# A change to a kernel

A Trainium2 kernel in raw Bass. Each change is traced through the code before it is run; then its result is given, and at the end why.

## The inputs

The reference program's inputs, by name, type and shape:

~~~text
x: float32 [4, 1024, 512]
cond_1024: float32 [4, 512]
itok_BxS_2_50255: int32 [4, 1024]
L0_cond_Wq1: float32 [512, 512]
L0_cond_bq1: float32 [512]
L0_cond_Wq2: float32 [512, 512]
L0_cond_bq2: float32 [512]
L0_cond_Wk1: float32 [512, 512]
L0_cond_bk1: float32 [512]
L0_cond_Wk2: float32 [512, 512]
L0_cond_bk2: float32 [512]
L0_cond_Wv: float32 [1024, 512]
L0_cond_bv: float32 [512]
L0_cond_alpha: float32 []
L1_cond_time_maa_k: float32 [512]
L1_cond_time_maa_r: float32 [512]
L1_cond_w_recept: float32 [512, 512]
L1_cond_w_key: float32 [16, 512, 1024]
L1_cond_w_value: float32 [16, 1024, 512]
~~~

## The kernel

This version passes the check below. Parts that the changes do not touch are left out, as marked.

~~~python
from contextlib import ExitStack
import concourse.bass as bass
from concourse import mybir
F32 = mybir.dt.float32
F32R = mybir.dt.float32r
I32 = mybir.dt.int32
U32 = mybir.dt.uint32
ACT = mybir.ActivationFunctionType
ALU = mybir.AluOpType
AX = mybir.AxisListType
P = 128
HASH_PRIME = 5099
MIN_CAPACITY = 4
def build(nc, A):
    B, S, D = A["x"].shape
    E, _, F = A["w_key"].shape
    N = B * S
    CAP = max(MIN_CAPACITY, N // E)
    DC = D // P
    J = S // P
    JH = J // 2
    SH = S // 2
    FC = F // P
    CT = CAP // P
    NT = B * J
    SCALE = 1.0 / float(D) ** 0.5
    RAW = 4
    UNITS = 8
    KU = UNITS // 2
    RES = 4
    assert (D, J, FC, CT, E) == (512, 8, 8, 2, 16)
    xk_dram = nc.dram_tensor("xk_slots", (2 * N, D), F32, kind="Internal").ap()
    y_dram = nc.dram_tensor("y_slots", (N + 1, D), F32, kind="Internal").ap()
    shift_dram = nc.dram_tensor("shifted", (B, P + 1, D), F32, kind="Internal").ap()
    crow_dram = nc.dram_tensor("cond_rows", (B, D), F32, kind="Internal").ap()
# ... lines 36 to 39 left out
    with ExitStack() as ctx:
        def sem(name):
            return ctx.enter_context(nc.semaphore(name))
        def alloc(stack):
            return lambda name, shape, dt: stack.enter_context(nc.sbuf_tensor(name, shape, dt))
# ... lines 45 to 116 left out
        with ExitStack() as room:
# ... lines 118 to 121 left out
            with ExitStack() as inner:
                sbf = alloc(inner)
                xrT_hi = sbf("xrT_hi", [P, 2, D], F32R)
                xrT_lo = sbf("xrT_lo", [P, 2, D], F32R)
            with ExitStack() as inner:
                wr_raw = alloc(inner)("wr_raw", [P, DC, D], F32)
            xe_hi = sbm("xe_hi", [P, DC, CAP], F32R)
# ... lines 129 to 131 left out
            xrow = sbm("xrow", [P, CT, D], F32)
            with ExitStack() as inner:
                xr = alloc(inner)("xr", [P, 2, D], F32)
            relu = sbm("relu", [P, 2, CAP], F32)
            hsq = sbm("hsq", [P, 2, CAP], F32)
# ... lines 137 to 139 left out
            gate_early = sbm("gate_early", [P, 3, D], F32)
        with ExitStack() as room:
            sbf = alloc(room)
            y_got = sbf("y_got", [P, J, D], F32)
            res = sbf("res", [P, RES, D], F32)
            gate = sbf("gate", [P, J, D], F32)
        ps = ctx.enter_context(nc.psum_tensor("ps", [P, 8, 512], F32))
# ... lines 147 to 149 left out
        def tr_bank(n):
            return ps[:, 2 + n % 3, :]
        def out_bank(n):
            return ps[:, 6 + n % 2, :]
        ld_wq, ld_wk, ld_x, ld_wv2, ld_wv1 = (sem(n) for n in ("ld_wq", "ld_wk", "ld_x", "ld_wv2", "ld_wv1"))
        ld_tok, ld_small, ld_x1, ld_brow, ld_wr, ld_before = (
            sem(n) for n in ("ld_tok", "ld_small", "ld_x1", "ld_brow", "ld_wr", "ld_before"))
        ld_raw = [sem(f"ld_raw{i}") for i in range(RAW)]
        ld_xrow = sem("ld_xrow")
        consts_ok, own_ok, tot_ok, earlier_done, index_ok = (
            sem(n) for n in ("consts_ok", "own_ok", "tot_ok", "earlier_done", "index_ok"))
        misc_done, misc_ok = sem("misc_done"), sem("misc_ok")
        mean_ok, wv_hi_ok, wv_lo_ok, crow_ok, crow_stored = (
            sem(n) for n in ("mean_ok", "wv_hi_ok", "wv_lo_ok", "crow_ok", "crow_stored"))
        zeroed, zero_row, cond_rows = sem("zeroed"), sem("zero_row"), sem("cond_rows")
        tr_done, tr_hi, tr_lo = sem("tr_done"), sem("tr_hi"), sem("tr_lo")
        out_done, out_hi, out_free = sem("out_done"), sem("out_hi"), sem("out_free")
        s_done, max_done, exp_done = sem("s_done"), sem("max_done"), sem("exp_done")
        row_done, row_ok, x1_ok = sem("row_done"), sem("row_ok"), sem("x1_ok")
        shift_out, shift_in = sem("shift_out"), sem("shift_in")
        scattered = [sem(f"scattered{i}") for i in range(2)]
        t_done, t_hi, t_lo = sem("t_done"), sem("t_hi"), sem("t_lo")
        v_used, w_hi, w_lo = sem("v_used"), sem("w_hi"), sem("w_lo")
        h_done, relu_ok, h_hi_ok, h_lo_ok = sem("h_done"), sem("relu_ok"), sem("h_hi_ok"), sem("h_lo_ok")
        y_done, y_copied = sem("y_done"), sem("y_copied")
        y_stored = [sem(f"y_stored{i}") for i in range(CT)]
        xr_ok, g_t_done, g_t_hi, g_t_lo = sem("xr_ok"), sem("g_t_done"), sem("g_t_hi"), sem("g_t_lo")
        g_done, gate_ok, res_ok = sem("g_done"), sem("gate_ok"), sem("res_ok")
        y_here = [sem(f"y_here{i}") for i in range(J)]
        stored = [sem(f"stored{i}") for i in range(RES)]
        settled = sem("settled")
        dve_chain, pool_chain = sem("dve_chain"), sem("pool_chain")
        inv_ok, xr_sub, xr_mul = sem("inv_ok"), sem("xr_sub"), sem("xr_mul")
        vsum_step, xk_step, idx_copied, hsq_ok, scaled, scaled_even = (
            sem(n) for n in ("vsum_step", "xk_step", "idx_copied", "hsq_ok", "scaled", "scaled_even"))
        TR0, OUT0, HI0 = 8, 6, 4
        def TR(b, k):
            return TR0 + (8 + 2 * J) * b + k
        def OUT(b, k):
            return OUT0 + 24 * b + k
        def PV(b, i):
            return OUT(b, 12 + i if i < 3 else 16 + i)
        def HI(b, k):
            return HI0 + 16 * b + k
        def W(e, u):
            return UNITS * e + u
        def MT(e, g):
            return DC + 2 * e + g
        def half(p):
            return 1 - p
        def query(i):
            return (i + JH) % J
        EARLY = 3
        def gate_tile(b, k):
            return k if not isinstance(b, int) or b else (1, 2, 3, 0, 4, 5, 6, 7)[k]
        def gate_at(b, k):
            return gate_early[:, k, :] if isinstance(b, int) and b == 0 and k < EARLY else gate[:, k, :]
        def tile(b, j):
            return x1[:, bass.ds((b * J + j) * D, D)]
        def batch_of(view, b):
            return view[b] if isinstance(b, int) else view[bass.ds(b, 1)].rearrange("a p n -> (a p) n")
        block = ctx.enter_context(nc.Block())
        @block.sync
        def _(sp):
            x_in_flat = x_in[:].rearrange("p j d -> p (j d)")
            sp.dma_start(wq_raw[:], A["Wq2"].rearrange("(c p) e -> p c e", p=P)).then_inc(ld_wq, 16)
            sp.dma_start(wk_raw[:], A["Wk2"].rearrange("(c p) e -> p c e", p=P)).then_inc(ld_wk, 16)
            sp.dma_start(x_in_flat, x_v[0][:, half(0) * JH * D:(half(0) + 1) * JH * D]).then_inc(ld_x, 16)
            sp.dma_start(wv1_raw[:], A["Wv"][0:D, :].rearrange("(c p) e -> p c e", p=P)).then_inc(ld_wv1, 16)
            def load_half(b, p, after):
                h = half(p)
                sp.wait_ge(tr_done, after + 1)
                sp.dma_start(x_in_flat, batch_of(x_v, b)[:, h * JH * D:(h + 1) * JH * D]).then_inc(ld_x, 16)
            def load_residual(b):
                sp.dma_start(x1[:, bass.ds(b * J * D, J * D)], batch_of(x_v, b)).then_inc(ld_x1, 16)
            def load_row(b):
                sp.dma_start(b_row[:], crow_dram[bass.ds(b, 1), :].partition_broadcast(P)).then_inc(ld_brow, 16)
            load_half(0, 1, TR(0, 3))
            sp.dma_start(wv2_raw[:], A["Wv"][D:2 * D, :].rearrange("(c p) e -> p c e", p=P)).then_inc(ld_wv2, 16)
            sp.wait_ge(crow_ok, 1)
# ... lines 230 to 236 left out
            sp.dma_start(xk_dram[0:N, :].rearrange("(p r) d -> p r d", p=P),
                         dx[:].unsqueeze(1).broadcast_to((P, N // P, D))).then_inc(zeroed, 16)
            def batch_loads(b, last):
                load_half(b, 1, TR(b, 3))
                if not last:
                    load_half(b + 1, 0, TR(b, 7))
                sp.wait_ge(ld_x1, 16 * b)
                load_residual(b)
                sp.wait_ge(x1_ok, J * b)
                load_row(b)
            with sp.Fori(1, B - 1) as b:
                batch_loads(b, False)
            batch_loads(B - 1, True)
            def load_unit(e, u):
                if u < KU:
                    src = wkey_v[bass.ds(e, 1), :, :, u * CAP:(u + 1) * CAP].rearrange("a p c f -> (a p) c f")
                    dst = w_raw[:, u % RAW, :].rearrange("p (c f) -> p c f", c=DC)
                else:
                    v = 2 * (u - KU)
                    src = wval_v[bass.ds(e, 1), :, v:v + 2, :].rearrange("a p k d -> (a p) k d")
                    dst = w_raw[:, u % RAW, :].rearrange("p (k d) -> p k d", k=2)
                sp.dma_start(dst, src).then_inc(ld_raw[u % RAW], 16)
            def load_rows(e):
                sp.dma_start(xrow[:], xk_dram[bass.ds(e * CAP, CAP), :].rearrange("(t p) d -> p t d", p=P)
                             ).then_inc(ld_xrow, 16)
            sp.wait_ge(out_done, OUT(B - 1, 18) + 1)
            for u in range(RAW):
                load_unit(0, u)
            sp.wait_ge(tr_done, TR(B - 1, 23) + 1)
            sp.dma_start(wr_raw[:], A["w_recept"].rearrange("(c p) d -> p c d", p=P)).then_inc(ld_wr, 16)
            for q in scattered:
                sp.wait_ge(q, 16 * NT // 2)
            load_rows(0)
            def load_before(b):
                sp.dma_start(x_before[:], batch_of(shift_dram[:, 0:P, :], b)).then_inc(ld_before, 16)
            load_before(0)
            def expert_loads(e, first, last):
                for u in range(RAW if first else 0, UNITS):
                    sp.wait_ge(w_lo, W(e, u) - RAW + 1)
                    load_unit(e, u)
                if not last:
                    sp.wait_ge(t_done, MT(e, 1) + 1)
                    load_rows(e + 1)
            expert_loads(0, True, False)
            with sp.Fori(1, E - 1) as e:
                expert_loads(e, False, False)
            expert_loads(E - 1, False, True)
            def batch_results(b, last):
                for k in range(J):
                    j = gate_tile(b, k)
                    sp.wait_ge(res_ok, b * J + k + 1)
                    sp.dma_start(batch_of(out_v, b)[:, j * D:(j + 1) * D], res[:, k % RES, :]
                                 ).then_inc(stored[k % RES], 16)
                    if j == 0 and not last:
                        load_before(b + 1)
            batch_results(0, False)
            with sp.Fori(1, B - 1) as b:
                batch_results(b, False)
            batch_results(B - 1, True)
            for q in stored:
                sp.wait_ge(q, 16 * NT // RES)
        @block.scalar
        def _(act):
            def hi(out, in_, done, bias=0.0, scale=1.0, func=ACT.Copy):
                nc.scalar.activation(out, in_, func, bias=bias, scale=scale).then_inc(done, 1)
            def tr_split(n, out):
                act.wait_ge(tr_done, n + 1)
                hi(out, tr_bank(n), tr_hi)
            act.dma_start(tok[:].rearrange("p (b j) -> p b j", b=B),
                          A["tok"].rearrange("b (p j) -> p b j", p=P)).then_inc(ld_tok, 16)
            for dst, src in ((bq4[:], A["bq2"].rearrange("(c p) -> c p", p=P)),
                             (cond4[:], A["cond"]),
                             (bv4[:], A["bv"].rearrange("(a d) -> a d", a=1).partition_broadcast(B)),
                             (alpha[:], A["alpha"].rearrange("(a d) -> a d", a=1).partition_broadcast(P)),
                             (mk_row[:], A["mk"].rearrange("(a d) -> a d", a=1).partition_broadcast(P)),
                             (mr_row[:], A["mr"].rearrange("(a d) -> a d", a=1).partition_broadcast(P))):
                act.dma_start(dst, src).then_inc(ld_small, 16)
            for k in range(2 * DC):
                tr_split(k, (wqT_hi, wkT_hi)[k // DC][:, k % DC, :])
            def x_split(b, p):
                h = half(p)
                for c in range(DC):
                    act.wait_ge(tr_done, TR(b, DC * p + c) + 1)
                    hi(xT_hi[:, c, h * SH:(h + 1) * SH], tr_bank(TR0 + DC * p + c), tr_hi)
# ... lines 321 to 328 left out
            def z_split(b, k0):
                for c in range(DC):
                    act.wait_ge(out_done, OUT(b, k0 + c) + 1)
                    hi(z_hi[:, c, :], out_bank(OUT0 + k0 + c), out_hi, bias=u_col[:, c, 0:1], func=ACT.Identity)
            def batch(b, first):
                if not first:
                    x_split(b, 0)
                x_split(b, 1)
# ... lines 337 to 343 left out
                for i in range(J):
# ... lines 345 to 347 left out
                    if i == 0:
                        for j in range(J):
                            act.wait_ge(out_done, OUT(b, DC + j) + 1)
                            if j == 0:
                                act.wait_ge(vsum_step, (2 * J - 1) * b)
                                if first:
                                    act.wait_ge(crow_stored, 16)
                            hi(v_hi[:, j, :], out_bank(OUT0 + DC + j), out_hi)
                    for g in range(2):
                        act.wait_ge(tr_done, TR(b, 8 + 2 * i + g) + 1)
                        hi(pT_hi[:, JH * g:JH * (g + 1), :].rearrange("p a n -> p (a n)"),
                           tr_bank(TR0 + 8 + 2 * i + g), tr_hi)
                    if i == JH - 1:
                        z_split(b, 15)
            batch(0, True)
            with act.Fori(1, B) as b:
                batch(b, False)
            def unit_split(e, u, first):
                act.wait_ge(ld_raw[u % RAW], 16 * (2 * e + u // RAW + 1))
                if first:
                    act.wait_ge(tr_done, TR(B - 1, 23) + 1)
                else:
                    if u < KU:
                        act.wait_ge(h_done, FC * (e - 1) + 2 * u + 2)
                    elif u < UNITS - 1:
                        act.wait_ge(v_used, (KU - 1) * (e - 1) + u - KU + 1)
                    else:
                        act.wait_ge(y_done, CT * e)
                hi(wu_hi[:, u, :], w_raw[:, u % RAW, :], w_hi)
            def rows_split(e):
                for g in range(2):
                    act.wait_ge(t_done, MT(e, g) + 1)
                    hi(xe_hi[:, 2 * g:2 * g + 2, :].rearrange("p a n -> p (a n)"), ps[:, g, :], t_hi)
            def copy_y_half(e, t):
                act.wait_ge(y_done, CT * e + t + 1)
                act.wait_ge(y_stored[t], 16 * e)
                nc.scalar.activation(y_out[:, t, :], ps[:, 6 + t, :], ACT.Copy).then_inc(y_copied, 1)
            def copy_y(e):
                for t in range(CT):
                    copy_y_half(e, t)
            def hidden(e, first):
                for f in range(FC):
                    act.wait_ge(h_done, FC * e + f + 1)
                    if not (first and f < 2):
                        act.wait_ge(h_lo_ok, FC * e + f - 1)
                    nc.scalar.activation(relu[:, f % 2, :], ps[:, 2 + f % 4, 0:CAP], ACT.Relu).then_inc(relu_ok, 1)
                    act.wait_ge(relu_ok, FC * e + f + 1)
                    nc.scalar.activation(h_hi[:, f, :], relu[:, f % 2, :], ACT.Square).then_inc(h_hi_ok, 1)
                    if f % 2:
                        unit_split(e, KU + f // 2, first)
            def gate_split(n, k, first):
                act.wait_ge(g_t_done, n + 1)
                if not (first and k < 2):
                    act.wait_ge(g_done, n - 1)
                hi(xrT_hi[:, k % 2, :], ps[:, k % 2, :], g_t_hi)
            def sigmoid(b, k, first):
                n = b * J + k
                act.wait_ge(g_done, n + 1)
                if not first:
                    act.wait_ge(res_ok, n - J + 1)
                nc.scalar.activation(gate_at(b, k), ps[:, 6 + k % 2, :], ACT.Sigmoid).then_inc(gate_ok, 1)
            for u in range(KU):
                unit_split(0, u, True)
            act.wait_ge(vsum_step, (2 * J - 1) * B)
            for g in range(DC):
                act.wait_ge(t_done, g + 1)
                hi(wrT_hi[:, g, :], ps[:, g % 2, :], t_hi)
            gate_split(0, 0, True)
            for k in range(1, EARLY):
                gate_split(k, k, True)
                sigmoid(0, k - 1, True)
            sigmoid(0, EARLY - 1, True)
            rows_split(0)
            hidden(0, True)
            with act.Fori(1, E) as e:
                rows_split(e)
                for u in range(KU):
                    unit_split(e, u, False)
                copy_y(e - 1)
                hidden(e, False)
            copy_y_half(E - 1, 0)
            gate_split(EARLY, EARLY, True)
            copy_y_half(E - 1, 1)
            for k in range(EARLY + 1, J):
                gate_split(k, k, True)
                sigmoid(0, k - 1, True)
            with act.Fori(1, B) as b:
                for k in range(J):
                    gate_split(b * J + k, k, False)
                    if k:
                        sigmoid(b, k - 1, False)
                    else:
                        sigmoid(b - 1, J - 1, False)
            sigmoid(B - 1, J - 1, False)
        @block.vector
        def _(dve):
            chain = [0]
            def link(op):
                chain[0] += 1
                op.then_inc(dve_chain, 1)
                dve.wait_ge(dve_chain, chain[0])
            tt, ts, stt = nc.vector.tensor_tensor, nc.vector.tensor_scalar, nc.vector.scalar_tensor_tensor
            def lo(out, in_, hi_part, done):
                tt(out, in_, hi_part.bitcast(F32), ALU.subtract).then_inc(done, 1)
            for k in range(2 * DC):
                dve.wait_ge(tr_hi, k + 1)
                lo((wqT_lo, wkT_lo)[k // DC][:, k % DC, :], tr_bank(k), (wqT_hi, wkT_hi)[k // DC][:, k % DC, :], tr_lo)
            def x_split(b, p):
                h = half(p)
                for c in range(DC):
                    dve.wait_ge(tr_hi, TR(b, DC * p + c) + 1)
                    lo(xT_lo[:, c, h * SH:(h + 1) * SH], tr_bank(TR0 + DC * p + c),
                       xT_hi[:, c, h * SH:(h + 1) * SH], tr_lo)
            x_split(0, 0)
            dve.wait_ge(misc_ok, 1)
            for k in range(2):
                tt(bq_lo[:, :, k], misc_ps[:, 0:DC], bq_hi[:, :, k].bitcast(F32), ALU.subtract)
            nc.vector.tensor_copy(condT[:].rearrange("p c b -> p (c b)"), misc_ps[:, DC:DC + DC * B]
                                  ).then_inc(misc_ok, 1)
            dve.wait_ge(ld_small, 16 * 6)
            dve.wait_ge(consts_ok, 1)
            link(ts(rest[:], alpha[:], -1.0, 1.0, ALU.mult, ALU.add))
            ts(mean_w[:], mean_w[:], alpha[:], None, ALU.mult).then_inc(mean_ok, 1)
            dve.wait_ge(ld_tok, 16)
            link(ts(e_int[:], tok[:], E - 1, None, ALU.bitwise_and))
            link(ts(tok[:], e_int[:], float(HASH_PRIME % E), None, ALU.mult))
            link(ts(e_int[:], tok[:], E - 1, None, ALU.bitwise_and))
            link(nc.vector.tensor_copy(e_f[:], e_int[:]))
# ... lines 476 to 481 left out
            for b in range(1, B - 1):
                link(tt(earlier[:, b, :], earlier[:, b - 1, :], tot[:, b - 1, :], ALU.add))
            tt(earlier[:, B - 1, :], earlier[:, B - 2, :], tot[:, B - 2, :], ALU.add).then_inc(tot_ok, 1)
            for k in range(DC):
                dve.wait_ge(out_hi, k + 1)
                stt(m_lo[:, k, :], out_bank(k), SCALE, m_hi[:, k, :].bitcast(F32), ALU.mult, ALU.subtract
                    ).then_inc(out_free, 1)
            dve.wait_ge(out_done, 5)
            ts(u_col[:].rearrange("p c k -> p (c k)"), out_bank(4)[:, 0:2 * DC], SCALE, None, ALU.mult
               ).then_inc(out_free, 1)
            dve.wait_ge(out_done, 6)
            tt(crow4[:], out_bank(5)[0:B, :], bv4[:], ALU.add).then_inc(out_free, 1)
            dve.wait_ge(out_free, 6)
            ts(crow4[:], crow4[:], rest[0:B, :], None, ALU.mult).then_inc(crow_ok, 1)
            def token_slots():
                dve.wait_ge(earlier_done, 1)
                link(nc.vector.tensor_copy(rank[:, :, 0, :], row_ps[:, 0:B * E].rearrange("p (b e) -> p b e", b=B)))
                for j in range(1, J):
                    link(tt(rank[:, :, j, :], rank[:, :, j - 1, :], onehot[:, :, j - 1, :], ALU.add))
                rank_f = rank[:].rearrange("p b j e -> p (b j e)")
                link(tt(rank_f, rank_f, onehot[:].rearrange("p b j e -> p (b j e)"), ALU.mult))
# ... lines 503 to 513 left out
            def pv_evacuate(b, i):
                dve.wait_ge(out_done, PV(b, i) + 1)
                dve.wait_ge(ld_x1, 16 * (b + 1))
                dve.wait_ge(inv_ok, b * J + i + 1)
                row = tile(b, query(i))
                stt(row, out_bank(PV(0, i)), row_inv[:, i:i + 1], row, ALU.mult, ALU.add
                    ).then_inc(out_free, 1)
            def z_split(b, k0, h0):
                for c in range(DC):
                    dve.wait_ge(out_hi, HI(b, h0 + c) + 1)
                    stt(z_lo[:, c, :], out_bank(OUT0 + k0 + c), u_col[:, c, 0:1], z_hi[:, c, :].bitcast(F32),
                        ALU.add, ALU.subtract).then_inc(out_free, 1)
            def batch(b, first):
# ... lines 527 to 535 left out
                for i in range(J):
# ... lines 537 to 545 left out
                    if i == 3:
                        dve.wait_ge(row_done, b + 1)
                        dve.wait_ge(ld_brow, 16 * (b + 1))
                        tt(b_row[:], row_ps, b_row[:], ALU.add).then_inc(row_ok, 1)
                    dve.wait_ge(exp_done, b * J + i + 1)
                    nc.vector.reciprocal(row_inv[:, i:i + 1], row_sum[:, i:i + 1]).then_inc(inv_ok, 1)
                    for g in range(2):
                        dve.wait_ge(tr_hi, TR(b, 8 + 2 * i + g) + 1)
                        lo(pT_lo[:, JH * g:JH * (g + 1), :].rearrange("p a n -> p (a n)"),
                           tr_bank(TR0 + 8 + 2 * i + g),
                           pT_hi[:, JH * g:JH * (g + 1), :].rearrange("p a n -> p (a n)"), tr_lo)
                    if first and i == 0:
                        token_slots()
                    if i == JH - 1:
                        z_split(b, 15, 12)
            batch(0, True)
            with dve.Fori(1, B) as b:
                batch(b, False)
            def unit_split(e, u):
                dve.wait_ge(w_hi, W(e, u) + 1)
                lo(wu_lo[:, u, :], w_raw[:, u % RAW, :], wu_hi[:, u, :], w_lo)
            def rows_split(e):
                for g in range(2):
                    dve.wait_ge(t_hi, MT(e, g) + 1)
                    lo(xe_lo[:, 2 * g:2 * g + 2, :].rearrange("p a n -> p (a n)"), ps[:, g, :],
                       xe_hi[:, 2 * g:2 * g + 2, :].rearrange("p a n -> p (a n)"), t_lo)
            def shifted_rows(b, k, rows):
                n, j = b * J + k, gate_tile(b, k)
                if j == 0:
                    dve.wait_ge(ld_before, 16 * (b + 1))
                before = x_before[:] if j == 0 else tile(b, j - 1)
                row = rows[:, k % 2, :]
                tt(row, before, tile(b, j), ALU.subtract).then_inc(xr_sub, 1)
                dve.wait_ge(xr_sub, n + 1)
                tt(row, row, mr_row[:], ALU.mult).then_inc(xr_mul, 1)
                dve.wait_ge(xr_mul, n + 1)
                tt(row, row, tile(b, j), ALU.add).then_inc(xr_ok, 1)
            def gate_split(n, k):
                dve.wait_ge(g_t_hi, n + 1)
                lo(xrT_lo[:, k % 2, :], ps[:, k % 2, :], xrT_hi[:, k % 2, :], g_t_lo)
            dve.wait_ge(tr_done, TR(B - 1, 23) + 1)
            dve.wait_ge(x1_ok, J)
            shifted_rows(0, 0, xr_early)
            shifted_rows(0, 1, xr_early)
            pv_evacuate(B - 1, J - 1)
            for g in range(DC):
                dve.wait_ge(t_hi, g + 1)
                lo(wrT_lo[:, g, :], ps[:, g % 2, :], wrT_hi[:, g, :], t_lo)
            for k in range(EARLY):
                gate_split(k, k)
                if k + 2 < EARLY:
                    dve.wait_ge(g_t_done, k + 1)
                    shifted_rows(0, k + 2, xr_early)
            for u in range(KU):
                unit_split(0, u)
            rows_split(0)
            for u in range(KU, UNITS):
                unit_split(0, u)
            with dve.Fori(1, E) as e:
                rows_split(e)
                for u in range(UNITS):
                    unit_split(e, u)
            def scale_y(b, k):
                j = gate_tile(b, k)
                dve.wait_ge(gate_ok, b * J + k + 1)
                dve.wait_ge(y_here[j], 16 * (b + 1))
                tt(y_got[:, j, :], y_got[:, j, :], gate_at(b, k), ALU.mult).then_inc(scaled_even, 1)
            LAG = 5
            dve.wait_ge(h_lo_ok, FC * E)
            dve.wait_ge(x1_ok, NT)
            for k in range(EARLY, J):
                if k >= EARLY + 2:
                    dve.wait_ge(g_t_done, k - 1)
                shifted_rows(0, k, xr)
                if k > EARLY:
                    gate_split(k - 1, k - 1)
            for k in range(0, J - LAG, 2):
                scale_y(0, k)
            with dve.Fori(1, B) as b:
                for k in range(J):
                    dve.wait_ge(g_t_done, b * J + k - 1)
                    shifted_rows(b, k, xr)
                    gate_split(b * J + k - 1, (k - 1) % 2)
                    if (k - LAG) % 2 == 0:
                        if k >= LAG:
                            scale_y(b, k - LAG)
                        else:
                            scale_y(b - 1, k - LAG + J)
            gate_split(NT - 1, 1)
            for k in range(J - LAG, J):
                if k % 2 == 0:
                    scale_y(B - 1, k)
        @block.gpsimd
        def _(pool):
            chain = [0]
            def link(op):
                chain[0] += 1
                op.then_inc(pool_chain, 1)
                pool.wait_ge(pool_chain, chain[0])
            def settle():
                pool.sem_inc(settled, 1)
            tt = nc.gpsimd.tensor_tensor
            link(nc.gpsimd.memset(ident[:], 0.0))
            link(nc.gpsimd.affine_select(out=ident[:], in_=ident[:], compare_op=ALU.not_equal, fill=1.0, base=0,
                                         pattern=[[-1, P]], channel_multiplier=1))
            link(nc.gpsimd.memset(upper[:], 1.0))
            link(nc.gpsimd.affine_select(out=upper[:], in_=upper[:], compare_op=ALU.is_gt, fill=0.0, base=0,
                                         pattern=[[1, P]], channel_multiplier=-1))
            link(nc.gpsimd.memset(ones[:], 1.0))
            link(nc.gpsimd.memset(dx[:], 0.0))
            nc.gpsimd.memset(mean_w[:], -1.0 / S).then_inc(consts_ok, 1)
            nc.gpsimd.iota(own_i[:].rearrange("p (b j) -> p b j", b=B), [[S, B], [1, J]], base=N,
                           channel_multiplier=J).then_inc(own_ok, 1)
            pool.dma_start(shift_dram[:, 0, :], A["cond"]).then_inc(cond_rows, 16)
            pool.dma_start(y_dram[N:N + 1, :], dx[0:1, :]).then_inc(zero_row, 16)
            pool.wait_ge(zeroed, 16)
            pool.wait_ge(zero_row, 16)
            pool.wait_ge(cond_rows, 16)
            def x1_tile(b, i):
                pool.wait_ge(out_free, PV(b, i) + 1)
                pool.wait_ge(row_ok, b + 1)
                settle()
                row = tile(b, query(i))
                tt(row, row, b_row[:], ALU.add).then_inc(x1_ok, 1)
                pool.wait_ge(x1_ok, b * J + i + 1)
            def xk_tile(b, k, j, before):
                step = 3 * (b * J + k)
                settle()
                tt(dx[:], before, tile(b, j), ALU.subtract).then_inc(xk_step, 1)
                pool.wait_ge(xk_step, step + 1)
                tt(dx[:], dx[:], mk_row[:], ALU.mult).then_inc(xk_step, 1)
                pool.wait_ge(xk_step, step + 2)
                pool.wait_ge(scattered[k % 2], 16 * (b * (J // 2) + k // 2))
                settle()
                tt(xk[:, k % 2, :], dx[:], tile(b, j), ALU.add).then_inc(xk_step, 1)
                pool.wait_ge(xk_step, step + 3)
                settle()
                pool.indirect_dma_start(
                    out=xk_dram, out_offset=bass.IndirectOffsetOnAxis(ap=idx_now[:, j:j + 1].bitcast(U32), axis=0),
                    in_=xk[:, k % 2, :], in_offset=None).then_inc(scattered[k % 2], 16)
            def batch(b, first):
# ... lines 687 to 690 left out
                settle()
                nc.gpsimd.tensor_copy(idx_now[:], scat_idx[:, bass.ds(b * J, J)]).then_inc(idx_copied, 1)
                steps = 2 * J - 1
                if not first:
                    pool.wait_ge(row_done, b)
                pool.wait_ge(out_free, OUT(b, DC) + 1)
                tt(dx[:], v_hi[:, 0, :].bitcast(F32), v_lo[:, 0, :].bitcast(F32), ALU.add).then_inc(vsum_step, 1)
                for k in range(1, steps):
                    j = (k + 1) // 2
                    if k % 2:
                        pool.wait_ge(out_free, OUT(b, DC + j) + 1)
                    pool.wait_ge(vsum_step, steps * b + k)
                    tt(dx[:], dx[:], (v_hi, v_lo)[(k + 1) % 2][:, j, :].bitcast(F32), ALU.add).then_inc(vsum_step, 1)
                pool.wait_ge(idx_copied, b + 1)
                for i in range(J):
                    j = query(i)
# ... lines 707 to 710 left out
                    if i:
                        if j == 0:
                            pool.wait_ge(shift_in, 16 * (b + 1))
                        xk_tile(b, i - 1, j, tile(b, j - 1) if j else x_before[:])
                    if j == J - 1:
                        pool.wait_ge(shift_out, 16 * (b + 1))
                        settle()
                        pool.dma_start(x_before[:], batch_of(shift_dram[:, 0:P, :], b)).then_inc(shift_in, 16)
                xk_tile(b, J - 1, query(0), tile(b, query(J - 1)))
            batch(0, True)
            with pool.Fori(1, B) as b:
                batch(b, False)
            def hidden(e, first):
                for f in range(FC):
                    n = FC * e + f
                    pool.wait_ge(relu_ok, n + 1)
                    tt(hsq[:, f % 2, :], relu[:, f % 2, :], relu[:, f % 2, :], ALU.mult).then_inc(hsq_ok, 1)
                    pool.wait_ge(hsq_ok, n + 1)
                    pool.wait_ge(h_hi_ok, n + 1)
                    tt(h_lo[:, f, :], hsq[:, f % 2, :], h_hi[:, f, :].bitcast(F32), ALU.subtract
                       ).then_inc(h_lo_ok, 1)
            def store_y(e):
                for t in range(CT):
                    pool.wait_ge(y_copied, CT * e + t + 1)
                    settle()
                    pool.dma_start(y_dram[bass.ds(e * CAP + t * P, P), :], y_out[:, t, :]).then_inc(y_stored[t], 16)
            hidden(0, True)
            with pool.Fori(1, E) as e:
                store_y(e - 1)
                hidden(e, False)
            store_y(E - 1)
            def indices(b):
                settle()
                nc.gpsimd.tensor_copy(idx_now[:], gath_idx[:, bass.ds(b * J, J)]).then_inc(idx_copied, 1)
                pool.wait_ge(idx_copied, B + b + 1)
                settle()
            def gather(j):
                pool.indirect_dma_start(
                    out=y_got[:, j, :], out_offset=None, in_=y_dram,
                    in_offset=bass.IndirectOffsetOnAxis(ap=idx_now[:, j:j + 1].bitcast(U32), axis=0)
                ).then_inc(y_here[j], 16)
            for q in scattered:
                pool.wait_ge(q, 16 * NT // 2)
            for q in y_stored:
                pool.wait_ge(q, 16 * E)
            indices(0)
            for k in range(J):
                gather(gate_tile(0, k))
            def batch_results(b, first, last):
                for k in range(J):
                    n, j = b * J + k, gate_tile(b, k)
                    pool.wait_ge(y_here[j], 16 * (b + 1))
                    if k % 2 == 0:
                        pool.wait_ge(scaled_even, b * (J // 2) + k // 2 + 1)
                    else:
                        pool.wait_ge(gate_ok, n + 1)
                        tt(y_got[:, j, :], y_got[:, j, :], gate_at(b, k), ALU.mult).then_inc(scaled, 1)
                        pool.wait_ge(scaled, b * (J // 2) + k // 2 + 1)
                    if not (first and k < RES):
                        pool.wait_ge(stored[k % RES], 16 * (b * (J // RES) + k // RES))
                    settle()
                    tt(res[:, k % RES, :], y_got[:, j, :], tile(b, j), ALU.add).then_inc(res_ok, 1)
                    if not last:
                        settle()
                        nc.gpsimd.tensor_copy(idx_now[:, j:j + 1], gath_idx[:, bass.ds((b + 1) * J + j, 1)]
                                              ).then_inc(idx_copied, 1)
                        pool.wait_ge(idx_copied, B + 1 + n + 1)
                        pool.wait_ge(res_ok, n + 1)
                        settle()
                        gather(j)
            batch_results(0, True, False)
            with pool.Fori(1, B - 1) as b:
                batch_results(b, False, False)
            batch_results(B - 1, False, True)
        @block.tensor
        def _(pe):
            def mm3(out, l_hi, l_lo, r_hi, r_lo, start, stop):
                nc.tensor.matmul(out, l_hi, r_hi, start=start, stop=False)
                nc.tensor.matmul(out, l_hi, r_lo, start=False, stop=False)
                return nc.tensor.matmul(out, l_lo, r_hi, start=False, stop=stop)
            pe.wait_ge(consts_ok, 1)
            for k in range(2 * DC):
# ... lines 793 to 801 left out
            def transpose_x(b, p):
                pe.wait_ge(ld_x, 16 * (2 * b + p + 1))
                for c in range(DC):
                    pe.wait_ge(tr_lo, TR(b, DC * p + c) - 2)
                    for t in range(JH):
                        op = nc.tensor.transpose(tr_bank(TR0 + DC * p + c)[:, t * P:(t + 1) * P],
                                                 x_in[:, t, c * P:(c + 1) * P], ident[:])
                    op.then_inc(tr_done, 1)
# ... lines 810 to 825 left out
            counts = row_ps[:, 0:B * E]
            nc.tensor.matmul(counts, upper[:], tot[:].rearrange("p b e -> p (b e)"), start=True, stop=False)
            nc.tensor.matmul(counts, ones[:], earlier[:].rearrange("p b e -> p (b e)"), start=False, stop=True
                             ).then_inc(earlier_done, 1)
# ... lines 830 to 842 left out
            def z_tiles(b, p):
                k0, h = 15 if p else 0, half(p)
                pe.wait_ge(tr_lo, TR(b, DC * (p + 1) - 1) + 1)
                for t in range(DC):
                    pe.wait_ge(out_free, OUT(b, k0 + t) - 1)
                    for c in range(DC):
                        op = mm3(out_bank(OUT0 + k0 + t), m_hi[:, c, t * P:(t + 1) * P], m_lo[:, c, t * P:(t + 1) * P],
                                 xT_hi[:, c, h * SH:(h + 1) * SH], xT_lo[:, c, h * SH:(h + 1) * SH],
                                 c == 0, c == DC - 1)
                    op.then_inc(out_done, 1)
            def v_tiles(b):
                for j in range(J):
                    pe.wait_ge(out_free, OUT(b, DC + j) - 1)
                    for c in range(DC):
                        op = mm3(out_bank(OUT0 + DC + j), xT_hi[:, c, j * P:(j + 1) * P], xT_lo[:, c, j * P:(j + 1) * P],
                                 wv_hi[:, c, :], wv_lo[:, c, :], c == 0, c == DC - 1)
                    op.then_inc(out_done, 1)
            def scores(b, i):
                q = (i % JH) * P
                for k in range(2):
                    for c in range(DC):
                        if i % JH == 0 and k == 0:
                            pe.wait_ge(out_free, OUT(b, (15 if i else 0) + c) + 1)
                        if i == 0 and k == 0 and c == 0:
                            pe.wait_ge(tr_lo, TR(b, 2 * DC - 1) + 1)
                        op = mm3(ps[:, k, :], z_hi[:, c, q:q + P], z_lo[:, c, q:q + P],
                                 xT_hi[:, c, k * SH:(k + 1) * SH], xT_lo[:, c, k * SH:(k + 1) * SH],
                                 c == 0, c == DC - 1)
                op.then_inc(s_done, 1)
            def transpose_p(b, i):
                pe.wait_ge(exp_done, b * J + i + 1)
                for g in range(2):
                    pe.wait_ge(tr_lo, TR(b, 8 + 2 * i + g) - 2)
                    for t in range(JH):
                        k = JH * g + t
                        op = nc.tensor.transpose(tr_bank(TR0 + 8 + 2 * i + g)[:, t * P:(t + 1) * P],
                                                 prob[:, k * P:(k + 1) * P], ident[:])
                    op.then_inc(tr_done, 1)
            def values(b, i):
                pe.wait_ge(out_free, PV(b, i) - 1)
                for j in range(J):
                    if j % JH == 0:
                        pe.wait_ge(tr_lo, TR(b, 8 + 2 * i + j // JH) + 1)
                    if i == 0 and j == 0:
                        pe.wait_ge(out_free, OUT(b, 2 * DC + JH - 1) + 1)
                    op = mm3(out_bank(PV(0, i)), pT_hi[:, j, :], pT_lo[:, j, :], v_hi[:, j, :], v_lo[:, j, :],
                             j == 0, j == J - 1)
                op.then_inc(out_done, 1)
            def mean_row(b):
                pe.wait_ge(vsum_step, (2 * J - 1) * (b + 1))
                pe.wait_ge(mean_ok, 1)
                nc.tensor.matmul(row_ps, mean_w[:], dx[:], start=True, stop=True).then_inc(row_done, 1)
            def batch(b, first):
                if not first:
# ... lines 897 to 925 left out
            def transpose_xr(n, k, rows, first):
                pe.wait_ge(xr_ok, n + 1)
                if not (first and k < 2):
                    pe.wait_ge(g_t_lo, n - 1)
                for c in range(DC):
                    op = nc.tensor.transpose(ps[:, k % 2, c * P:(c + 1) * P], rows[:, k % 2, c * P:(c + 1) * P],
                                             ident[:])
                op.then_inc(g_t_done, 1)
            def gate_product(n, k, first):
                pe.wait_ge(g_t_lo, n + 1)
                if not (first and k < 2):
                    pe.wait_ge(gate_ok, n - 1)
                for c in range(DC):
                    op = mm3(ps[:, 6 + k % 2, :], xrT_hi[:, k % 2, c * P:(c + 1) * P], xrT_lo[:, k % 2, c * P:(c + 1) * P],
                             wrT_hi[:, c, :], wrT_lo[:, c, :], c == 0, c == DC - 1)
                op.then_inc(g_done, 1)
# ... lines 942 to 948 left out
            def transpose_rows(e):
                pe.wait_ge(ld_xrow, 16 * (e + 1))
                for g in range(2):
                    pe.wait_ge(t_lo, MT(e, g) - 1)
                    for c in range(2):
                        for t in range(CT):
                            op = nc.tensor.transpose(ps[:, g, c * CAP + t * P:c * CAP + (t + 1) * P],
                                                     xrow[:, t, (2 * g + c) * P:(2 * g + c + 1) * P], ident[:])
                    op.then_inc(t_done, 1)
# ... lines 958 to 984 left out
            def expert_out(e):
                for t in range(CT):
                    expert_out_half(e, t)
            pe.wait_ge(g_t_lo, EARLY)
            transpose_rows(0)
            hidden(0, True)
            pe.wait_ge(gate_ok, EARLY)
            with pe.Fori(1, E) as e:
                transpose_rows(e)
# ... lines 994 to 1005 left out
_INS = {"x": "x", "cond": "cond_1024", "tok": "itok_BxS_2_50255", "Wq2": "L0_cond_Wq2", "bq2": "L0_cond_bq2",
# ... lines 1007 to 1009 left out
def kernel(**inputs):
# ... lines 1011 to 1016 left out
    for short, name in _INS.items():
        a = _np.ascontiguousarray(inputs[name])
        arrays[f"in_{name}"] = a
        args[short] = nc.dram_tensor(f"in_{name}", a.shape, _mybir.dt.from_np(a.dtype), kind="ExternalInput").ap()
    args["out"] = nc.dram_tensor("out_0", inputs["x"].shape, _mybir.dt.float32, kind="ExternalOutput").ap()
# ... lines 1022 to 1025 left out
~~~

## The check

Each version is built for the chip and then run in the instruction-level simulator with its race detector on. The run must end, and the outputs must be finite and agree with the reference within bounds. A version can fail by a data race, a semaphore race, a deadlock, NaN or inf, wrong values, a read of memory that it has not written, or a refusal by the build. The simulator fills memory that was never written with NaN and refuses most reads of bytes that still belong to an earlier tile.

## Change 1, to the kernel above

~~~diff
--- before.py
+++ after.py
@@ -180,8 +180,8 @@
         settled = sem("settled")
         dve_chain, pool_chain = sem("dve_chain"), sem("pool_chain")
         inv_ok, xr_sub, xr_mul = sem("inv_ok"), sem("xr_sub"), sem("xr_mul")
-        vsum_step, xk_step, idx_copied, hsq_ok, scaled, scaled_even = (
-            sem(n) for n in ("vsum_step", "xk_step", "idx_copied", "hsq_ok", "scaled", "scaled_even"))
+        vsum_step, xk_step, idx_copied, hsq_ok, scaled, scaled_pool = (
+            sem(n) for n in ("vsum_step", "xk_step", "idx_copied", "hsq_ok", "scaled", "scaled_pool"))
         TR0, OUT0, HI0 = 8, 6, 4
         def TR(b, k):
             return TR0 + (8 + 2 * J) * b + k
@@ -199,9 +199,15 @@
             return 1 - p
         def query(i):
             return (i + JH) % J
+        POOL_SCALES = (3, 7)
         EARLY = 3
         def gate_tile(b, k):
             return k if not isinstance(b, int) or b else (1, 2, 3, 0, 4, 5, 6, 7)[k]
+        def pool_scales(k):
+            return k in POOL_SCALES
+        def scaled_at(b, k):
+            mine = [i for i in range(J) if pool_scales(i) == pool_scales(k)]
+            return len(mine) * b + mine.index(k) + 1
         def gate_at(b, k):
             return gate_early[:, k, :] if isinstance(b, int) and b == 0 and k < EARLY else gate[:, k, :]
         def tile(b, j):
@@ -404,7 +410,7 @@
                 n = b * J + k
                 act.wait_ge(g_done, n + 1)
                 if not first:
-                    act.wait_ge(res_ok, n - J + 1)
+                    act.wait_ge(scaled_pool if pool_scales(k) else scaled, scaled_at(b - 1, k))
                 nc.scalar.activation(gate_at(b, k), ps[:, 6 + k % 2, :], ACT.Sigmoid).then_inc(gate_ok, 1)
             for u in range(KU):
                 unit_split(0, u, True)
@@ -431,13 +437,16 @@
             for k in range(EARLY + 1, J):
                 gate_split(k, k, True)
                 sigmoid(0, k - 1, True)
-            with act.Fori(1, B) as b:
+            def gates(b, first):
                 for k in range(J):
                     gate_split(b * J + k, k, False)
                     if k:
                         sigmoid(b, k - 1, False)
                     else:
-                        sigmoid(b - 1, J - 1, False)
+                        sigmoid(b - 1, J - 1, first)
+            gates(1, True)
+            with act.Fori(2, B) as b:
+                gates(b, False)
             sigmoid(B - 1, J - 1, False)
         @block.vector
         def _(dve):
@@ -609,8 +618,7 @@
                 j = gate_tile(b, k)
                 dve.wait_ge(gate_ok, b * J + k + 1)
                 dve.wait_ge(y_here[j], 16 * (b + 1))
-                tt(y_got[:, j, :], y_got[:, j, :], gate_at(b, k), ALU.mult).then_inc(scaled_even, 1)
-            LAG = 5
+                tt(y_got[:, j, :], y_got[:, j, :], gate_at(b, k), ALU.mult).then_inc(scaled, 1)
             dve.wait_ge(h_lo_ok, FC * E)
             dve.wait_ge(x1_ok, NT)
             for k in range(EARLY, J):
@@ -619,22 +627,24 @@
                 shifted_rows(0, k, xr)
                 if k > EARLY:
                     gate_split(k - 1, k - 1)
-            for k in range(0, J - LAG, 2):
-                scale_y(0, k)
-            with dve.Fori(1, B) as b:
+            def gate_rows(b, k):
+                dve.wait_ge(g_t_done, b * J + k - 1)
+                shifted_rows(b, k, xr)
+                gate_split(b * J + k - 1, (k - 1) % 2)
+            with dve.Fori(1, B - 1) as b:
                 for k in range(J):
-                    dve.wait_ge(g_t_done, b * J + k - 1)
-                    shifted_rows(b, k, xr)
-                    gate_split(b * J + k - 1, (k - 1) % 2)
-                    if (k - LAG) % 2 == 0:
-                        if k >= LAG:
-                            scale_y(b, k - LAG)
-                        else:
-                            scale_y(b - 1, k - LAG + J)
+                    gate_rows(b, k)
+                    if not pool_scales(k):
+                        scale_y(b - 1, k)
+            todo = [(b, k) for b in (B - 2, B - 1) for k in range(J) if not pool_scales(k)]
+            for k in range(J):
+                gate_rows(B - 1, k)
+                for _ in range(2):
+                    if todo[0] <= (B - 1, k - 2):
+                        scale_y(*todo.pop(0))
             gate_split(NT - 1, 1)
-            for k in range(J - LAG, J):
-                if k % 2 == 0:
-                    scale_y(B - 1, k)
+            for b, k in todo:
+                scale_y(b, k)
         @block.gpsimd
         def _(pool):
             chain = [0]
@@ -760,12 +770,12 @@
                 for k in range(J):
                     n, j = b * J + k, gate_tile(b, k)
                     pool.wait_ge(y_here[j], 16 * (b + 1))
-                    if k % 2 == 0:
-                        pool.wait_ge(scaled_even, b * (J // 2) + k // 2 + 1)
+                    if pool_scales(k):
+                        pool.wait_ge(gate_ok, n + 1)
+                        tt(y_got[:, j, :], y_got[:, j, :], gate_at(b, k), ALU.mult).then_inc(scaled_pool, 1)
+                        pool.wait_ge(scaled_pool, scaled_at(b, k))
                     else:
-                        pool.wait_ge(gate_ok, n + 1)
-                        tt(y_got[:, j, :], y_got[:, j, :], gate_at(b, k), ALU.mult).then_inc(scaled, 1)
-                        pool.wait_ge(scaled, b * (J // 2) + k // 2 + 1)
+                        pool.wait_ge(scaled, scaled_at(b, k))
                     if not (first and k < RES):
                         pool.wait_ge(stored[k % RES], 16 * (b * (J // RES) + k // RES))
                     settle()
~~~

### Trace

1. The hunks, in the diff's order.
 - Semaphore `scaled_even` goes; `scaled_pool` comes.
 - New helpers `POOL_SCALES = (3, 7)`, `pool_scales`, `scaled_at`.
 - ACT `sigmoid`: the wait before overwriting `gate` moves from `res_ok` to `scaled` or `scaled_pool`.
 - ACT loop: `gates(1, True)` is unrolled, then `Fori(2, B)`.
 - DVE `scale_y`: increments `scaled`; `LAG` goes.
 - DVE loop: static `scale_y(0, k)` for k = 0, 2 goes; `Fori(1, B - 1)` runs `gate_rows(b, k)` and `scale_y(b - 1, k)`; the last batch is drained through `todo`.
 - Pool `batch_results`: multiplies only k = 3, 7, else waits on `scaled`.
 Buffers: `y_got`, `gate`, `gate_early`. No allocation and no PSUM bank changes.

2. Constants. CT = 2 gives CAP = 256; with E = 16, N = 4096. J = 8 gives S = 1024, so B = 4 and NT = 32. Hence DVE's `Fori(1, B - 1)` runs b = 1, 2, and `todo` covers batches 2 and 3.

3. Counts of `scaled_at`. The DVE list is k = 0,1,2,4,5,6, six per batch; Pool's is 3,7, two per batch. `scaled_at(0, 0)` = 1, `scaled_at(0, 6)` = 6, `scaled_at(1, 0)` = 7, `scaled_at(2, 0)` = 13. DVE is the only engine that increments `scaled`, Pool the only one for `scaled_pool`, each in ascending k. DVE emits batch 0 in trip b = 1, batch 1 in trip b = 2, batches 2 and 3 from `todo`. The totals 24 and 8 fit every wait.

4. Does the new ACT wait protect `gate`? Sigmoid (b, k) overwrites `gate[:, k, :]`, whose last reader should be the multiply of (b-1, k). `scaled_at(b - 1, k)` names that multiply. In `gates(1, True)` sigmoid (0, 7) takes no wait, and no earlier gate sits in that slot. In `Fori(2, B)` at b = 2 and k = 0, sigmoid (1, 7) waits for `scaled_pool` ≥ 2, which is Pool's (0, 7). By index the protection is sound.

5. Could these waits form a cycle? DVE's trip b = 1, k = 0 waits for `g_t_done` ≥ 7, makes rows 8, splits 7, then scales with `gate_ok` ≥ 1 and `y_here` ≥ 16. ACT then reaches sigmoid (1, 0), wanting `scaled` ≥ 1, which DVE gives there. Sigmoid (1, 3) wants `scaled_pool` ≥ 1; Pool's k = 3 of batch 0 needs `gate_ok` ≥ 4 and `scaled` ≥ 3 from earlier iterations, which DVE gives at k = 2.
 Tail: at k = 0, 1, 2 `todo` pops batch 2's six entries. At k = 3, (3, 0) and (3, 1) satisfy `<= (3, 1)`; (3, 1) needs `gate_ok` 26, thus the split of 25, done at `gate_rows(3, 2)`. At k = 4, (3, 2) pops; at 6, (3, 4); at 7, (3, 5); (3, 6) follows the final split. The list is never empty when indexed. No cycle shows.

6. Does `scale_y(b - 1, k)` address batch 0 properly in trip b = 1? Here `b` is the loop variable of `dve.Fori`, so `b - 1` is an expression, not a Python int. `batch_of` itself branches on `isinstance(b, int)` to use `bass.ds` for such values. The code in the body is emitted once for both trips. Two helpers therefore give the general form:
 - `gate_tile`: `return k if not isinstance(b, int) or b else (1, 2, 3, 0, 4, 5, 6, 7)[k]` returns k.
 - `gate_at`: `gate_early[:, k, :] if isinstance(b, int) and b == 0 and k < EARLY else gate[:, k, :]` returns `gate[:, k, :]`.
 Batch 0 needs tiles 1, 2, 3 and `gate_early` for k = 0, 1, 2.
 Before the change this never mattered: batch 0's k = 0 and 2 were emitted by `scale_y(0, k)` with an int, k = 1 belonged to Pool with `batch_results(0, True, False)`, and inside the loop only k = 4 and 6 of batch b-1 appeared, where both helpers agree.

7. Who writes `gate[:, 0, :]` before DVE's first trip reads it? ACT's early sigmoids are `sigmoid(0, k - 1, True)` and `sigmoid(0, EARLY - 1, True)` with int 0, so k = 0, 1, 2 land in `gate_early`. Batch 0's k = 3..7 land in `gate[:, 3..7, :]`. The first writer of `gate[:, 0, :]` is sigmoid (1, 0), which waits for `scaled` ≥ `scaled_at(0, 0)` = 1. That increment comes from the very multiply that reads `gate[:, 0, :]`. So on every schedule the read precedes the first write under that name. Its own waits, `gate_ok` ≥ 1 and `y_here[0]` ≥ 16, are met, so it does execute. `gate` is allocated in the last `room`, after the earlier ones closed, so those bytes are either unwritten or another buffer's. The same holds for k = 1 and 2.

8. What follows from the wrong tile? Pool at batch 0, k = 0 takes j = 1 and after `scaled` ≥ 1 adds `y_got[:, 1, :]` into `res`, then gathers batch 1 into that tile. DVE at k = 1 multiplies `y_got[:, 1, :]` in place with only `gate_ok` ≥ 2 and `y_here[1]` ≥ 16. Nothing orders that gather and this multiply: also a data race, and the gated values would be wrong. It comes after the k = 0 multiply of step 7, whose increment releases Pool.

9. Legality of the moved multiplies: DVE reads `y_got` and `gate`, both full 128-partition SBUF tensors in F32, which VectorE may read. Lines left out (`hidden`, `expert_out_half`, `kernel` and others) do not read or write `gate`.

10. Weighing. The waits and counts hold, but the loop form loses batch 0's special addressing. The first bad event, certain on every schedule, is DVE's read of `gate[:, 0, :]` before anyone writes it. The race on `y_got[:, 1, :]` is next, then NaN or wrong values downstream. The forecast is a refused read of memory not yet written as `gate`.

Verdict before the run: it reads memory that it has not written, or goes out of bounds (chance of passing: 2 in 100).

### Result

The version deadlocked.

~~~text
DeadlockException: Deadlock detected!
simulate(): machine quiescent with 5 timeline(s) still parked — deadlock:
  Core 0: DVE waits for SP, SP waits for PL, PL waits for DVE.
  The program has branches, so an instruction said to be still to come may never run.
  Core 0: DVE is stuck at I-5798 (FusedRegOps, just before kernel.py:587): ld_before (Sem110) is 16 and must be >= 32. SP I-248 (DMACopy, kernel.py:277) would add 16, but comes 4 instructions after I-241, where SP is stuck; 1 more instruction would add to it.
  Core 0: SP is stuck at I-241 (DMACopy, kernel.py:294): res_ok (Sem167) is 0 and must be >= 1. PL I-2912 (TensorTensor, kernel.py:782) would add 1, but comes 1 instruction after I-2911, where PL is stuck; 23 more instructions would add to it.
  Core 0: PL is stuck at I-2911 (EventSemaphore, just before kernel.py:782): scaled (Sem190) is 0 and must be >= 1. DVE I-1853 (TensorTensor, kernel.py:621) would add 1, but comes 8 instructions after I-5798, where DVE is stuck; 17 more instructions would add to it.
  Core 0: ACT is stuck at I-933 (EventSemaphore, just before kernel.py:307): g_t_done (Sem162) is 8 and must be >= 9. PE I-5627 (Matmult, kernel.py:941) adds 1 on each pass of its loop, and PE is stuck in that loop at I-5622; 3 more instructions would add to it.
  Core 0: PE is stuck at I-5622 (RegisterAlu, just before kernel.py:941): xr_ok (Sem161) is 8 and must be >= 9. DVE I-1840 (TensorTensor, kernel.py:591) would add 1, but comes 4 instructions after I-5798, where DVE is stuck; 15 more instructions would add to it.
~~~

## Trying a fix

DVE, in trip b = 1 at k = 0, runs `gate_rows(b, k)` first; `shifted_rows` needs `ld_before` ≥ 32. SP issues `load_before(1)` only at batch 0's tile 0, k = 3, after `res_ok` ≥ 4, yet stands at `res_ok` ≥ 1. Pool stands at `scaled` ≥ 1, whose multiply follows DVE's blocked rows. ACT and PE merely wait for row 9. Step 5 missed the `ld_before` link. Dropping `LAG` set this off; later batches and the `todo` tail close the same cycle, since `load_before(b + 1)` needs (b, 0). A repair must multiply batch 0's k = 0 to 2 before the loop and (b, 0) before trip b + 1. Restoring the lag does both; integer batch 0 also cures the addressing fault of steps 6 and 7.

~~~diff
--- before.py
+++ after.py
@@ -632,10 +632,15 @@
                 shifted_rows(b, k, xr)
                 gate_split(b * J + k - 1, (k - 1) % 2)
+            LAG = 5
+            for k in range(J - LAG):
+                scale_y(0, k)
             with dve.Fori(1, B - 1) as b:
                 for k in range(J):
                     gate_rows(b, k)
-                    if not pool_scales(k):
-                        scale_y(b - 1, k)
-            todo = [(b, k) for b in (B - 2, B - 1) for k in range(J) if not pool_scales(k)]
+                    m = (k - LAG) % J
+                    if not pool_scales(m):
+                        scale_y(b if k >= LAG else b - 1, m)
+            todo = [(b, k) for b in (B - 2, B - 1) for k in range(J)
+                    if (b, k) >= (B - 2, J - LAG) and not pool_scales(k)]
             for k in range(J):
                 gate_rows(B - 1, k)
~~~

Batch 0's first three multiplies now let Pool reach `res_ok` 4, so `ld_before` reaches 32; each trip's k = 5 supplies the next load. `scaled` still rises in order: 3 before the loop, 6 per trip, then 9 from `todo`, total 24. In the loop batch 0 appears only with k = 4 to 6, where both helpers agree. The remaining risk is the tail's shorter lag against left-out PE order; its inputs are already produced, so passing is likely. Chance of passing: 89 in 100.

The patched version passed the check.

The run confirms that the deadlock is gone and that the patched order passes the check, not run on a chip. The fault is cured. Given up: in the loop each multiply again runs five positions behind its row, as before the change, instead of the same k one batch later. SP's `load_before`, tied to `res_ok` though only `shifted_rows` reads that copy of `x_before`, was another place to mend. The try's "must" is therefore too strict: it holds only while that load keeps its place behind `res_ok`, and then the multiplies have to come before `gate_rows(b + 1, 0)`, not necessarily before the loop or the trip.

## Why change 1 failed

Waits that need each other are met on no schedule, and the printed waits alone decide this. Before the change `scale_y(0, 0)` and `scale_y(0, 2)` stood before the loop, Pool made k = 1 and 3 itself, and each trip b made (b, 0) at k = 5. The Trainium skill's hang page names unsatisfiable semaphore waits as a cause of hangs, so a chip would hang too (not run).

The trace in hindsight. Step 5 went wrong: "makes rows 8, splits 7, then scales" assumes that making row 8 needs nothing more, and "No cycle shows" rests on that. `shifted_rows` prints `if j == 0:` and a wait on `ld_before`, which the step never followed to SP. Its tail passes over the same wait in `gate_rows(B - 1, 0)`.

Step 1 listed the removal of the static `scale_y(0, k)` calls, but no step asked what they released.

Step 7's "so it does execute" is false: that multiply stands behind `gate_rows(1, 0)`, where DVE is parked. Step 10 repeats both errors: of "The waits and counts hold" only the counts do, and the read it calls "certain on every schedule" is reached on none.

Steps 6 to 8 do describe a second, real addressing fault for batch 0, but it is never reached, so its outcome was not run. The patched version lacks it: `scale_y(0, k)` passes an int for k = 0 to 2, and in the loop batch 0 appears only at k = 4 to 6, where both helpers agree. The counts in steps 2 and 3 hold.

To carry over. When a change moves work to a later place in an engine's program, list every semaphore wait that now stands ahead of it, those inside helpers included, and follow each across the engines to its increment, to see whether one needs the moved work. In a loop, do this for the first trip, a later trip and the tail.
